# A change to a kernel

A Trainium2 kernel in raw Bass. Each change is traced through the code before it is run; then its result is given, and at the end why.

## The inputs

The reference program's inputs, by name, type and shape:

~~~text
x: float32 [16, 128, 512]
ctx_1024: float32 [16, 128, 256]
fside_BxSx2_0: float32 [16, 128, 2]
L0_xattn_Wq: float32 [512, 512]
L0_xattn_Wkv: float32 [256, 1024]
L0_xattn_Wout: float32 [512, 512]
L0_xattn_bout: float32 [512]
L0_ffn_gate_w: float32 [16, 512]
L0_ffn_bias: float32 [16]
L0_ffn_shared_w1: float32 [352, 512]
L0_ffn_shared_w3: float32 [352, 512]
L0_ffn_shared_w2: float32 [512, 352]
L0_ffn_w1: float32 [16, 352, 512]
L0_ffn_w3: float32 [16, 352, 512]
L0_ffn_w2: float32 [16, 512, 352]
~~~

## The kernel

This version passes the check below. Parts that the changes do not touch are left out, as marked.

~~~python
from contextlib import ExitStack
from math import pi
import concourse.bass as bass
from concourse import mybir
F32 = mybir.dt.float32
F16 = mybir.dt.float16
U32 = mybir.dt.uint32
I32 = mybir.dt.int32
ACT = mybir.ActivationFunctionType
ALU = mybir.AluOpType
AX_X = mybir.AxisListType.X
P = 128
B = 16
DIM, CTX_DIM = 512, 256
KC, KCC = DIM // P, CTX_DIM // P
HEADS, HD = 32, 16
PAIRS = HEADS // 2
STACK = 4 * HD
CH = 4
NCH = HEADS // CH
HALF = HEADS // 2
RING = 4
PLACED = 8
SUB = 2
# ... lines 25 to 30 left out
T = B * P
GROUPS = B * TOPK
LEAST = (T * TOPK) // (SUB * P)
TILES = LEAST + E - 1
SUBS = SUB * TILES
SHARED = B // SUB
# ... lines 37 to 40 left out
class TileSems:
    def __init__(self, sem):
        self.xT_loaded = [sem(f"xT_loaded{n}") for n in range(2)]
# ... lines 44 to 47 left out
        self.u_done = sem("u_done")
# ... lines 49 to 55 left out
def build(nc, x, ctxT, pos, wq, wkv, wo, bout, gateT, gbias, s13, s2, e13, e2, out):
    with ExitStack() as stack:
# ... lines 58 to 64 left out
        xn2T_dram = nc.dram_tensor("xn2T_dram", [T, 2 * DIM], F16, kind="Internal").ap()
        sums_dram = nc.dram_tensor("sums_dram", [HEADS, P], F32, kind="Internal").ap()
        stream = sb("stream", [P, B, DIM])
        used_twice = sb("used_twice", [P, 18 * DIM])
        wq16 = used_twice[:, 0:4 * DIM].bitcast(F16).rearrange("p (a c n) -> p a c n", a=2, c=KC)
        wkv16 = used_twice[:, 4 * DIM:8 * DIM].bitcast(F16).rearrange("p (a c n) -> p a c n", a=2, c=KCC)
        parts = used_twice[:, 8 * DIM:12 * DIM].bitcast(F16).rearrange("p (h k) -> p h k", k=STACK)
        wo16 = used_twice[:, 12 * DIM:16 * DIM].bitcast(F16).rearrange("p (a c n) -> p a c n", a=2, c=KC)
# ... lines 73 to 79 left out
        before = sb("before", [P, P], F16)
        ones16 = sb("ones16", [P, P], F16)
        carrier_dve, carrier_pool = sb("carrier_dve", [P, 1]), sb("carrier_pool", [P, 2 * SUB + 1])
# ... lines 83 to 87 left out
        ctx_sb = sb("ctx_sb", [P, 2, KCC, P])
        ctx16 = sb("ctx16", [P, 2, 2, KCC, P], F16)
# ... lines 90 to 98 left out
        vpad = used_twice_too[:, 0:4 * DIM].rearrange("p (b h d) -> p b h d", b=2, h=HEADS)
        spread16 = sb("spread16", [2 * HEADS, CH, P], F16)
# ... lines 101 to 105 left out
        sums = sb("sums", [HEADS, P])
        recip = sb("recip", [HEADS, P])
        recip16 = sb("recip16", [2 * HEADS, P], F16)
# ... lines 109 to 155 left out
        wq_in = w13[:, 0].rearrange("p c n -> p (c n)")[:, 0:KC * DIM].rearrange("p (c n) -> p c n", c=KC)
        wkv_in = w13[:, 1].rearrange("p c n -> p (c n)")[:, 0:KCC * 2 * DIM].rearrange("p (c n) -> p c n", c=KCC)
        wo_in = w2[:].rearrange("p b c n -> p (b c n)")[:, 0:KC * DIM].rearrange("p (c n) -> p c n", c=KC)
        from_at = sb("from_at", [P, 2, SUB], U32)
        to_at = sb("to_at", [P, 2, SUB], U32)
# ... lines 161 to 166 left out
        split = {0: split_in(used_twice_too[:, 0:each]), 1: split_in(used_twice[:, each:2 * each]),
                 "shared": split_in(used_twice[:, 0:each])}
        xe = sb("xe", [P, 2, 2, DIM], F16)
        xeT = sb("xeT", [P, 2, 2, KC, P], F16)
# ... lines 171 to 189 left out
        cleared = sem("cleared"); ident_ready = sem("ident_ready"); consts = sem("consts"); zeroed = sem("zeroed")
# ... lines 191 to 204 left out
        pv_done = sem("pv_done"); weighed_kept = sem("weighed_kept"); recip_step = sem("recip_step")
# ... lines 206 to 211 left out
        xn2_stored = sem("xn2_stored"); xn2T_stored = sem("xn2T_stored"); gate_done = sem("gate_done"); logits_kept = sem("logits_kept")
# ... lines 213 to 221 left out
        sems = TileSems(sem)
        out_stored = sem("out_stored"); y_added = sem("y_added")
# ... lines 224 to 226 left out
        v_part = bass.AP(by_pair.tensor, by_pair.offset, [by_pair.ap[0], [HEADS * 2 * HD, 2], [4 * HD, PAIRS], [2 * HD + 1, 2], [2, HD]])
        ones_part = bass.AP(by_pair.tensor, by_pair.offset + 1, [by_pair.ap[0], [4 * HD, 2 * PAIRS], [2 * HD - 1, 2], [2, HD]])
        q_part = parts[:, 0:HEADS].rearrange("p h (t u d) -> p h t u d", t=2, u=2)
        k_part = parts[:, HEADS:2 * HEADS]
        k_hi_part = bass.AP(k_part.tensor, k_part.offset, [k_part.ap[0], k_part.ap[1], [3 * HD, 2], [1, HD]])
        k_lo_part = k_part[:, :, HD:3 * HD].rearrange("p h (t d) -> p h t d", t=2)
        def twice_each(rows):
            return rows.rearrange("p (h o d) -> p h o d", o=1, d=HD).broadcast_to([P, HEADS, 2, HD])
# ... lines 235 to 238 left out
        def later(b, n):
            return not isinstance(b, int) or b >= n
        def pipeline(body, eng, first, last, loop_from, loops, ahead=()):
            def step(b, par):
                def on(d, part, *args):
                    if isinstance(b, int) and b + d == 0 and part in ahead:
                        return
                    if not isinstance(b, int) or 0 <= b + d < B:
                        part(b + d, (par + d) % 2, *args)
                body(b, on)
            for b in range(first, loop_from):
# ... lines 250 to 258 left out
        def pairs(body, eng, ahead=None, halves=False):
            kinds = ["shared"] * SHARED + ["routed"] * TILES + [None] * 2
            parts = [(u,) for u in range(SUB)] if halves else [()]
            def one(*args):
                for part in parts:
                    if ahead:
                        ahead(*args, *part)
                    body(*args, *part)
# ... lines 267 to 269 left out
            def one_if_used(j, *args):
                for part in parts:
                    if ahead and args[-1][2]:
                        with eng.If(count > j + (1 - SHARED)):
                            ahead(j, *args, *part)
                    body(j, *args, *part)
            def some_if_used(pairs_of):
                first, rest = pairs_of[0], pairs_of[1:]
                with eng.If(count > first[0] - SHARED):
                    one_if_used(*first)
                    if rest:
                        some_if_used(rest)
            for j in range(SHARED + 2):
                one(j, j % 2, kinds[j:j + 3])
            with eng.Fori(0, (LEAST - 4) // 2) as r:
                two(r, SHARED + 2)
            count = tile_count(eng)
            done = SHARED + LEAST - 2
            with eng.Fori(0, (TILES - 1 - LEAST) // 2) as r:
                some_if_used([(r * 2 + (done + u), u, ["routed"] * 3) for u in range(2)])
            some_if_used([(j, j % 2, kinds[j:j + 3]) for j in range(SHARED + TILES - 3, SHARED + TILES)])
            return count
        def split_no(j):
            return j - (SHARED - 2)
        assert SHARED % 2 == 0 and LEAST % 2 == 0 and TILES % 2 == 1
        @block.sync
        def _(sp):
            sp.nop().then_inc(xn2_stored, 16)
            sp.dma_start(stream[:, 0:1, :], x_t[:, 0:1, :]).then_inc(x_early, 16)
            sp.dma_start(wkv_in, wkv.rearrange("(c p) n -> p c n", p=P)).then_inc(w_kv, 16)
            sp.dma_start(ctx_sb[:, 0], ctxT[0].rearrange("(c p) t -> p c t", p=P)).then_inc(ctx_loaded, 16)
            sp.dma_start(wq_in, wq.rearrange("(c p) n -> p c n", p=P)).then_inc(w_q, 16)
# ... lines 302 to 306 left out
            sp.dma_start(wo_in, wo.rearrange("(c p) n -> p c n", p=P)).then_inc(w_o, 16)
# ... lines 308 to 313 left out
            def store_xn2T(b, par):
                sp.wait_ge(xn2T_ready, b + 1)
                if later(b, 1):
                    sp.wait_ge(xn2T_stored, b * 16)
                sp.dma_start(xn2T_dram[bass.ds(b * P, P)], xn2T[:].rearrange("p a c t -> p (a c t)")).then_inc(xn2T_stored, 16)
# ... lines 319 to 323 left out
            def turn_parts(b, par, to, ready, parts_ready, at, half):
# ... lines 325 to 327 left out
                sp.nop().then_inc(turning, 1)
                heads = slice(at + HALF * half, at + HALF * (half + 1))
                sp.dma_start_transpose(to[:, 8 * half:8 * half + 8, :], parts[:, heads, :].rearrange("p h k -> p (h k)")).then_inc(ready[half], 16)
            def store_sums(b, par):
                sp.wait_ge(weighed_kept, b * 2 + 2)
                sp.nop().then_inc(turning, 1)
                if later(b, 1):
                    sp.wait_ge(sums_loaded, b * 16)
                    sp.nop().then_inc(turning, 1)
# ... lines 337 to 344 left out
            def load_sums(b, par):
                sp.wait_ge(sums_stored, b * 32 + 32)
                sp.nop().then_inc(turning, 1)
                if later(b, 1):
                    sp.wait_ge(recip_step, b * 3 - 2)
# ... lines 350 to 352 left out
            def turn_k_parts(b, par, half):
                turn_parts(b, par, kT, kT_ready, k_parts, HEADS, half)
            def step(b, on):
# ... lines 356 to 361 left out
                on(-6, store_xn2T)
                on(-5, store_xn2)
                on(-1, turn_k_parts, 0)
                on(-1, turn_q_parts, 0)
                if isinstance(b, int) and b == B - 1:
                    sp.wait_ge(xn2T_stored, 2 * 16)
                    sp.dma_start(out[T:T + P], stream[:, 0, :]).then_inc(out_stored, 16)
                    for n in range(2):
                        sp.dma_start(xeT[:, n].rearrange("p a c t -> p (a c t)"), xn2T_dram[n * P:(n + 1) * P]).then_inc(sems.xT_loaded[n], 16)
            pipeline(step, sp, 1, B + 5, 8, (B - 2 - 8) // 2)
            def expert_of(j, kept):
                e = sp.value_load(tile_expert_i[0:1, bass.ds(j - SHARED, 1)], min_val=0, max_val=E - 1)
                new = {"cond": sp.value_load(tile_new[0:1, bass.ds(j - SHARED, 1)], min_val=0, max_val=1)} if kept else {}
                return e, new
            def load_weights(j, par, kept):
                e, new = expert_of(j, kept)
                done = split_no(j - 2) if kept else 1
                sp.wait_ge(lo13, done * KC)
                sp.dma_start(w13[:, par], e13[bass.ds(e, 1)].rearrange("o (c p) n -> p (o c) n", p=P), **new).then_inc(w13_loaded[par], 16)
# ... lines 381 to 386 stand in the diff
                    load_weights(j + 2, par, True)
            def pair(j, par, kinds):
                if kinds[0] == "shared":
                    if j in (FIRST, FIRST + 1):
                        sp.wait_ge(experts_known, 3)
# ... lines 392 to 397 stand in the diff
            sp.wait_ge(out_stored, (B + 1) * 16)
        @block.tensor
        def _(pe):
            def xn_transpose(b, par):
                pe.wait_ge(ln1_step, b * 4 + 4)
                if later(b, 1):
                    pe.wait_ge(xnT_lo, b)
                if later(b, 2):
                    pe.wait_ge(negT_ready, b - 1)
                for c in range(KC):
                    mm = pe.transpose(p_tr[:, c, :], xn[:, c * P:(c + 1) * P], ident[:])
                mm.then_inc(xnT_done, 1)
            PARTS = [(0, 0), (0, 1), (1, 0)]
            def product(to, rows, w, c, last):
                for r_part, w_part in PARTS:
                    mm = pe.matmul(to, rows[:, r_part, c, :], w[:, w_part, c, :],
                                   start=(c == 0 and r_part + w_part == 0), stop=(c == last and r_part == 1))
                return mm
            def project_q(b, par, c):
                if c == 0:
                    pe.wait_ge(xnT_lo, b + 1)
                    pe.wait_ge(turned_k, b * 3 + 3)
                    if not later(b, 1):
                        pe.wait_ge(w_lo, KCC + KC)
                mm = product(p_qk[:], xnT, wq16, c, KC - 1)
                if c == KC - 1:
                    mm.then_inc(q_done, 1)
            def project_k(b, par, c):
                if c == 0:
# ... lines 427 to 429 left out
                    else:
                        pe.wait_ge(w_lo, KCC)
                mm = product(p_qk[:], ctx16[:, par], wkv16[:, :, :, 0:DIM], c, KCC - 1)
                if c == KCC - 1:
                    mm.then_inc(k_done, 1)
            def project_v(b, par, c):
# ... lines 436 to 441 left out
                mm = product(p_v[:], ctx16[:, par], wkv16[:, :, :, DIM:2 * DIM], c, KCC - 1)
                if c == KCC - 1:
                    mm.then_inc(v_done, 1)
            def scores(b, par, cc):
# ... lines 446 to 450 left out
                elif later(b, 1):
# ... lines 452 to 464 left out
            def shifted_scores(b, par, cc):
                if cc == 0:
                    pe.wait_ge(negT_ready, b + 1)
                elif cc >= 2:
# ... lines 469 to 491 left out
            def spread_recip(b, par):
                if not later(b, 1):
                    pe.wait_ge(consts, 1)
                pe.wait_ge(recip_step, b * 3 + 3)
                for i in range(CH):
                    mm = pe.matmul(p_pv[:, i * P:(i + 1) * P], spread16[:, i, :], recip16[:], start=(i == 0), stop=(i == CH - 1), skip_group_check=True)
                mm.then_inc(spread_done, 1)
            def project_out(b, par, c):
                if c == 0:
                    pe.wait_ge(attnT_lo, b + 1)
                    if not later(b, 1):
                        pe.wait_ge(w_lo, KCC + 2 * KC)
                    last_v = B if isinstance(b, int) and b + 3 > B else b + 3
                    pe.wait_ge(v_ready, last_v)
                    if isinstance(b, int) and b + 3 > B:
                        pe.wait_ge(ln2_step, b * 5 - 4)
                mm = product(p_v[:], attnT, wo16, c, KC - 1)
                if c == KC - 1:
                    mm.then_inc(wo_done, 1)
            def xn2_transpose(b, par):
                pe.wait_ge(xn2_lo, b + 1)
                last_xn, last_neg = (min(b + 6, B), min(b + 4, B)) if isinstance(b, int) else (b + 6, b + 4)
# ... lines 514 to 530 left out
            def step(b, on):
# ... lines 532 to 550 left out
                if isinstance(b, int) and b == B + 1:
                    pe.wait_ge(turned_q, B * 3)
                    pe.wait_ge(lo13, KC)
                    gate(0, 0, 0, 0, "shared")
# ... lines 555 to 564 left out
                if isinstance(b, int) and b == B + 1:
                    pe.wait_ge(exp_ready, B * NCH)
                    up(0, 0, 0, 0, "shared")
            def rows_transpose(n, u, j):
                pe.wait_ge(sems.xe_gathered[u], (j - (SHARED - 1)) * 16)
# ... lines 570 to 572 left out
                mm.then_inc(sems.xeT_done, 1)
            def rows_by(w, p_out, at, u):
                for c in range(KC):
                    for x_part, w_part in PARTS:
                        mm = pe.matmul(p_out, xeT[:, u, x_part, c, :], w[:, w_part, c, at:at + INNER],
                                       start=(c == 0 and x_part + w_part == 0), stop=(c == KC - 1 and x_part == 1))
                return mm
            def gate(n, u, j, par, kind):
                if kind == "shared":
                    pe.wait_ge(sems.xT_loaded[u], j * 16 + 16)
                else:
                    pe.wait_ge(sems.xeT_ready, n - (B - 1))
                    pe.wait_ge(lo13, split_no(j) * KC)
                rows_by(split["shared" if kind == "shared" else par][0], p_g, 0, u).then_inc(sems.g_done, 1)
            def up(n, u, j, par, kind):
                rows_by(split["shared" if kind == "shared" else par][0], p_u, INNER, u).then_inc(sems.u_done, 1)
            def hidden_transpose(n):
                pe.wait_ge(sems.hidden_ready, n + 1)
                for c in range(len(ICH)):
                    mm = pe.transpose(p_hT[:, c * P:(c + 1) * P], hidden[:, c * P:(c + 1) * P], ident[:])
                mm.then_inc(sems.hT_done, 1)
            def down(n, u, j, par, kind):
                pe.wait_ge(sems.hT_hi, n + 1)
                pe.wait_ge(sems.hT_lo, n + 1)
                if later(n, 2):
                    pe.wait_ge(sems.y_ready, n - 1)
                if kind == "routed":
                    pe.wait_ge(lo2, split_no(j) * len(ICH))
                w = split["shared" if kind == "shared" else par][1]
# ... lines 602 to 605 left out
                mm.then_inc(sems.y_done, 1)
# ... lines 607 to 623 left out
            def pair(j, par, kinds):
                for u in range(SUB):
                    n = j * SUB + u
                    first = kinds[0] == "shared" and n == 0
                    following = (n + 1, 1, j, par, kinds[0]) if u == 0 else (n + 1, 0, j + 1, 1 - par, kinds[1])
                    if first:
# ... lines 630 to 632 left out
                    if following[-1]:
                        if not first:
                            gate(*following)
                        if kinds[0] == "shared" and n in (1, 2):
                            gate_logits(B - 3 + n, (B - 3 + n) % 2)
                        up(*following)
                    if kinds[1] == "routed":
                        rows_transpose(n + 2, u, j + 1)
                    if first:
# ... lines 642 to 645 left out
                    down(n, u, j, par, kinds[0])
                    if kinds[0] == "shared" and n in (0, 1):
                        xn2_transpose(B - 2 + n, n)
                    if kinds[0] == "shared":
# ... lines 650 to 658 left out
        def _(act):
# ... lines 660 to 697 left out
            def xn2T_copy(b, par):
                act.wait_ge(xn2T_done, b + 1)
                if later(b, 1):
                    act.wait_ge(gate_done, b)
                    act.wait_ge(xn2T_stored, b * 16)
# ... lines 703 to 716 left out
            def weights_high(to, rows, chunks, loaded):
                act.wait_ge(loaded, 16)
                for c in range(chunks):
                    act.activation(to[:, 0, c], rows[:, c], ACT.Copy, scale=W_SCALE).then_inc(w_hi, 1)
            def split_shared13():
                act.wait_ge(w_shared, 3 * 16)
                act.wait_ge(q_done, B)
                act.wait_ge(k_done, B)
                act.wait_ge(v_done, B)
                for c in range(KC):
                    act.activation(split["shared"][0][:, 0, c], w13[:, 0, c], ACT.Copy, scale=W_SCALE).then_inc(hi13, 1)
            def split_shared2():
                act.wait_ge(qT_ready[0], B * 16)
                for c, (i, k) in enumerate(ICH):
                    act.activation(split["shared"][1][0:k, 0, c], w2[0:k, 0, c], ACT.Copy, scale=W_SCALE).then_inc(hi2, 1)
# ... lines 732 to 735 left out
            weights_high(wkv16, wkv_in, KCC, w_kv)
# ... lines 737 to 741 left out
            weights_high(wq16, wq_in, KC, w_q)
            act.dma_start(stream[:, 4:B, :], x_t[:, 4:B, :]).then_inc(x_late, 16)
            act.wait_ge(zeroed, 1)
            def step(b, on):
                on(-3, exp, 0)
                on(-3, exp, 1)
                on(-3, exp, 2)
                on(-1, xnT_copy)
                on(-3, exp, 3)
                on(-4, attnT_high)
                on(-3, exp, 4)
                on(-3, exp, 5)
                on(-3, weighed_copy, 0)
                on(-3, exp, 6)
                on(-3, exp, 7)
                on(-2, v_copy)
                on(0, ctx_high)
                on(-3, weighed_copy, 1)
                on(-1, k_high)
# ... lines 761 to 766 stand in the diff
                if isinstance(b, int) and b == 4:
                    act.wait_ge(w_lo, KCC + 2 * KC)
                    act.dma_start(w13[:, 0], s13.rearrange("(c p) n -> p c n", p=P)).then_inc(w_shared, 16)
                    act.dma_start(w2[:, 0, 0:2, :], s2[0:2 * P].rearrange("(c p) n -> p c n", p=P)).then_inc(w_shared, 16)
                    act.dma_start(w2[0:ICH[2][1], 0, 2, :], s2[2 * P:INNER]).then_inc(w_shared, 16)
                if isinstance(b, int) and b == 2:
# ... lines 773 to 780 stand in the diff
                act.wait_ge(sems.xeT_done, n - (B - 1))
                act.wait_ge(sems.u_done, n - 1)
                act.copy(xeT[:, u], p_xT).then_inc(sems.xeT_ready, 1)
            def gate_act(n):
                act.wait_ge(sems.g_done, n + 1)
                if later(n, 1):
# ... lines 787 to 793 stand in the diff
                if later(n, 1):
                    act.wait_ge(sems.y_done, n)
                act.copy(hiddenT[:, 0], p_hT.rearrange("p (c t) -> p c t", t=P)).then_inc(sems.hT_hi, 1)
            def w13_high(j, par, c):
                if c == 0:
                    if isinstance(j, int) and j == SHARED:
                        act.wait_ge(table_made, 1)
                    act.wait_ge(w13_loaded[par], (j - SHARED - par) * 8 + 16)
                    act.wait_ge(sems.u_done, (j - 1) * SUB)
                act.activation(split[par][0][:, 0, c], w13[:, par, c], ACT.Copy, scale=W_SCALE).then_inc(hi13, 1)
            def w2_high(j, par, c):
                if c == 0:
                    act.wait_ge(w2_loaded[par], (j - SHARED - par) * 16 + 32)
# ... lines 807 to 816 stand in the diff
            def pair(j, par, kinds):
                n = j * SUB
                split_next = kinds[1] == "routed"
                first, second = (kinds[0] == "shared" and j == at for at in range(2))
                if first:
                    gate_act(n + 1)
                hT_high(n)
                if split_next:
                    w13_high(j + 1, 1 - par, 0)
                    w13_high(j + 1, 1 - par, 1)
                if first:
                    xn2_high(B - 2, 0)
                    keep_logits(B - 3, 1)
                    xn2T_copy(B - 2, 0)
                else:
                    gate_act(n + 1)
                if second:
                    keep_logits(B - 1, 1)
                    scores_of_experts()
# ... lines 836 to 844 stand in the diff
                    xn2_high(B - 1, 1)
                if split_next:
                    w2_high(j + 1, 1 - par, 0)
                    w2_high(j + 1, 1 - par, 1)
                if kinds[1]:
                    gate_act(n + 2)
                if first:
                    keep_logits(B - 2, 0)
# ... lines 853 to 861 stand in the diff
        def _(dve):
            def ln(step, per, at, b, rows, stats, mv, rstd_ready, rstd, to, part):
                base = b * per + at
                if part == "stats":
                    dve.bn_stats(stats[:], rows).then_inc(step, 1)
                    dve.wait_ge(step, base + 1)
                    dve.memset(carrier_dve[:], 0.0)
                    dve.bn_aggr(mv[:], stats[:]).then_inc(step, 1)
                    dve.wait_ge(step, base + 2)
                    dve.tensor_scalar(mv[:, 1:2], mv[:, 1:2], EPS, None, ALU.add).then_inc(step, 1)
                else:
                    dve.wait_ge(rstd_ready, b + 1)
                    dve.tensor_scalar(to, rows, mv[:, 0:1], rstd[:, 0:1], ALU.subtract, ALU.mult).then_inc(step, 1)
            def row(b):
                return stream[:, bass.ds(b, 1), :].rearrange("p o d -> p (o d)")
            def ln1_stats(b, par):
                if not later(b, 2):
                    dve.wait_ge(x_early, b * 16 + 16)
                elif not later(b, 4):
                    dve.wait_ge(x_next, 16)
                else:
                    dve.wait_ge(x_late, 16)
                ln(ln1_step, 4, 0, b, row(b), stats1, mv1, rstd1_ready, rstd1, xn[:], "stats")
            def ln1_norm(b, par):
                if later(b, 1):
                    dve.wait_ge(xnT_done, b)
                ln(ln1_step, 4, 0, b, row(b), stats1, mv1, rstd1_ready, rstd1, xn[:], "norm")
            def ln2_stats(b, par):
                dve.wait_ge(ln2_step, b * 5 + 1)
                dve.memset(carrier_dve[:], 0.0)
                ln(ln2_step, 5, 1, b, row(b), stats2, mv2, rstd2_ready, rstd2, xn2[:, par, :], "stats")
            def ln2_norm(b, par):
                if later(b, 2):
                    dve.wait_ge(xn2_lo, b - 1)
                ln(ln2_step, 5, 1, b, row(b), stats2, mv2, rstd2_ready, rstd2, xn2[:, par, :], "norm")
            def xnT_low(b, par):
# ... lines 898 to 904 stand in the diff
                dve.wait_ge(wo_done, b + 1)
                dve.wait_ge(bias_added, b + 1)
                dve.scalar_tensor_tensor(row(b), p_v[:], 1 / W_SCALE, row(b), ALU.mult, ALU.add).then_inc(ln2_step, 1)
            def turn(rows, at, b, done, turned, kept):
                dve.wait_ge(done, b + 1)
                if later(b, 1):
                    dve.wait_ge(kept, b)
                cos_b = cos_t[:, bass.ds(b, 1), :].broadcast_to([P, HEADS, HD])
                dve.tensor_tensor(rot[:, at:at + DIM].rearrange("p (h d) -> p h d", d=HD), rows.rearrange("p (h d) -> p h d", d=HD), cos_b, ALU.mult).then_inc(turned, 1)
                r4 = rows.rearrange("p (h r two) -> p h r two", two=2, r=ROT)
                s4 = swp[:, at:at + DIM].rearrange("p (h r two) -> p h r two", two=2, r=ROT)
                t4 = sin_t[:, bass.ds(b, 1), :].rearrange("p o (r two) -> p o r two", two=2)
                for side in range(2):
                    dve.tensor_tensor(s4[:, :, :, side], r4[:, :, :, 1 - side], t4[:, :, :, side].broadcast_to([P, HEADS, ROT]), ALU.mult).then_inc(turned, 1)
            def q_turn(b, par):
                turn(p_qk[:], 0, b, q_done, turned_q, q_parts)
            def k_turn(b, par):
                turn(p_qk[:], DIM, b, k_done, turned_k, k_parts)
            def row_max(b, par, c):
                dve.wait_ge(scored, b * (NCH // 2) + (c // 2 + 1))
                if c == 0 and later(b, 1):
                    dve.wait_ge(negT_done, b)
                at = CH * (c // 2)
                dve.tensor_reduce(negmax[:, c % 2, at:at + CH], p_scored(c)[:].rearrange("p (h t) -> p h t", t=P),
                                  AX_X, ALU.max, negate=True).then_inc(max_ready, 1)
            def neg_copy(b, par):
                dve.wait_ge(negT_done, b + 1)
                if later(b, 1):
                    dve.wait_ge(shifted, b * (NCH // 2))
                dve.tensor_copy(negmaxT[:], p_neg).then_inc(negT_ready, 1)
            def sums_invert(b, par):
                dve.wait_ge(sums_loaded, b * 16 + 16)
                dve.reciprocal(recip[:], sums[:]).then_inc(recip_step, 1)
# ... lines 938 to 944 stand in the diff
                dve.wait_ge(values_moved, b * 32 + 32)
                dve.wait_ge(spread_done, b + 1)
                if later(b, 1):
                    dve.wait_ge(attnT_lo, b)
                dve.tensor_tensor(attn[:], p_pv[:].rearrange("p (c t) -> p c t", t=P), values[:], ALU.mult).then_inc(attn_ready, 1)
            def w2_low(to, par, c):
                k = ICH[c][1]
                dve.scalar_tensor_tensor(to[1][0:k, 1, c], w2[0:k, par, c], W_SCALE, to[1][0:k, 0, c],
                                         ALU.mult, ALU.subtract).then_inc(lo2, 1)
            def w13_low(to, par, c):
                dve.scalar_tensor_tensor(to[0][:, 1, c], w13[:, par, c], W_SCALE, to[0][:, 0, c],
                                         ALU.mult, ALU.subtract).then_inc(lo13, 1)
            def split_shared13(chunks):
                dve.wait_ge(w_shared, 3 * 16)
                for c in chunks:
                    dve.wait_ge(hi13, c + 1)
                    w13_low(split["shared"], 0, c)
            def split_shared2():
                for c in range(len(ICH)):
                    dve.wait_ge(hi2, c + 1)
                    w2_low(split["shared"], 0, c)
            dve.memset(negmax[:], 0.0)
            dve.memset(hidden[:], 0.0)
            dve.memset(ones_part, 1 / W_SCALE).then_inc(zeroed, 1)
            dve.wait_ge(x_early, 16)
            ln1_stats(0, 0)
            ln1_norm(0, 0)
            dve.wait_ge(pos_loaded, 16)
            half = ROT // 2
            for p in range(2):
                for i in range(half):
                    last = dve.tensor_scalar(angle[:, :, p * half + i], pos_sb[:, :, p], 10000.0 ** (-i / half), None, ALU.mult)
            last.then_inc(trig, 1)
            dve.wait_ge(trig, 1)
            dve.tensor_scalar(turns[:], angle[:], 1 / (2 * pi), ROUND, ALU.mult, ALU.add).then_inc(trig, 1)
            dve.wait_ge(trig, 2)
            dve.tensor_scalar(turns[:], turns[:], -ROUND, -2 * pi, ALU.add, ALU.mult).then_inc(trig, 1)
            dve.wait_ge(trig, 3)
            dve.tensor_tensor(turns[:], turns[:], angle[:], ALU.add).then_inc(rot_setup, 1)
            dve.wait_ge(rot_setup, 1)
            dve.tensor_scalar(angle[:], turns[:], 3.1415925, -3.1415925, ALU.min, ALU.max).then_inc(rot_setup, 1)
            dve.wait_ge(rot_setup, 2)
# ... lines 987 to 993 stand in the diff
            sin_p = sin_t[:].rearrange("p b (r two) -> p b r two", two=2)
            dve.tensor_scalar(cos_p[:, :, :, 1], cos_p[:, :, :, 0], 1 / W_SCALE, None, ALU.mult)
            dve.tensor_scalar(sin_p[:, :, :, 0], sin_p[:, :, :, 1], -1 / W_SCALE, None, ALU.mult).then_inc(tables_ready, 1)
            dve.wait_ge(tables_ready, 1)
# ... lines 998 to 1007 stand in the diff
                on(0, ln1_norm)
                on(-2, row_max, 0)
                on(-2, row_max, 1)
                on(-5, ln2_norm)
                on(-2, row_max, 2)
                on(-2, row_max, 3)
# ... lines 1014 to 1031 stand in the diff
            def hidden_make(n):
                dve.wait_ge(sems.act_ready, n + 1)
                dve.wait_ge(sems.u_done, n + 1)
                if later(n, 1):
                    dve.wait_ge(sems.hT_done, n)
                dve.tensor_tensor(hidden[:, 0:INNER], p_u, act_g[:], ALU.mult).then_inc(sems.hidden_ready, 1)
            def hT_low(n):
                dve.wait_ge(sems.hT_hi, n + 1)
                dve.tensor_tensor(hiddenT[:, 1], p_hT.rearrange("p (c t) -> p c t", t=P), hiddenT[:, 0], ALU.subtract).then_inc(sems.hT_lo, 1)
            def y_take(n, u, j, par, kind):
                dve.wait_ge(sems.y_done, n + 1)
                if kind == "shared":
                    if not later(n, 1):
                        dve.wait_ge(out_stored, 16)
                    dve.scalar_tensor_tensor(row(n), p_y[u][:], W_SCALE ** -2, row(n), ALU.mult, ALU.add).then_inc(sems.y_ready, 1)
                else:
                    q = n - B
                    if later(j, SHARED + 2):
                        dve.wait_ge(y_added, (j - (SHARED + 1)) * (SUB * 16))
                    dve.tensor_scalar(ye[:, par, u], p_y[u][:], gate_at[:, bass.ds(q, 1)], None, ALU.mult).then_inc(sems.y_ready, 1)
# ... lines 1052 to 1092 left out
            def tiles_make():
                dve.wait_ge(counted, 1)
                rows = SUB * P
# ... lines 1096 to 1107 left out
            def slots_make():
                then(dve.scalar_tensor_tensor(work[:], each_e(first_slot[:], GROUPS), float(SUB * P), p_rank, ALU.mult, ALU.add))
# ... lines 1110 to 1123 left out
            def gates_of(part):
                to, of = ((number_at[:, :, 1, :], gate_hi), (gate_lo_at, gate_lo))[part]
                then(dve.tensor_tensor(to, in_sub[:], each_sub(of), ALU.mult))
                if part == 1:
                    dve.nop().then_inc(placed, 1)
# ... lines 1129 to 1147 left out
            def beside(n, part):
                for do, *args in routing_work.get((n, part), ()):
                    do(*args)
            def w13_next(j, par, chunks):
                for c in chunks:
                    dve.wait_ge(hi13, split_no(j) * KC - (KC - 1 - c))
                    w13_low(split[par], par, c)
            def w2_next(j, par, chunks):
                for c in chunks:
                    dve.wait_ge(hi2, split_no(j) * len(ICH) - (len(ICH) - 1 - c))
                    w2_low(split[par], par, c)
            def pair(j, par, kinds):
                for u, split_next, before_hidden, after_hidden in ((0, w13_next, (0, 1), (2, 3)), (1, w2_next, (0, 1), (2,))):
                    n = j * SUB + u
                    hT_low(n)
                    if kinds[0] == "shared" and n == 1:
                        ln2_norm(B - 1, 1)
                    if kinds[1] == "routed":
                        split_next(j + 1, 1 - par, before_hidden)
                    if kinds[0] == "shared":
                        beside(n, 0)
                    if u == 0 or kinds[1]:
                        hidden_make(n + 1)
                    if kinds[0] == "shared" and n == 0:
                        residual(B - 1, 1)
                        ln2_stats(B - 1, 1)
                    if kinds[1] == "routed":
                        split_next(j + 1, 1 - par, after_hidden)
                    if kinds[0] == "shared":
                        beside(n, 1)
                    y_take(n, u, j, par, kinds[0])
            pairs(pair, dve)
        @block.gpsimd
        def _(pool):
# ... lines 1182 to 1193 left out
            pool.memset(ident16[:], 0.0).then_inc(cleared, 1)
            pool.wait_ge(cleared, 3)
            for m in (ident, ident16):
                pool.affine_select(out=m[:], in_=m[:], compare_op=ALU.not_equal, fill=1.0, base=0,
                                   pattern=[[-1, P]], channel_multiplier=1).then_inc(cleared, 1)
            pool.wait_ge(cleared, 5)
            pool.nop().then_inc(ident_ready, 1)
            rstd1_make(0, 0)
            ctx_low(0, 0)
            pool.dma_start(bout_sb[:], bout.partition_broadcast(P)).then_inc(w_bout, 16)
            pool.memset(before[:], 1.0).then_inc(cleared, 1)
            pool.memset(ones16[:], 1.0).then_inc(cleared, 1)
            pool.memset(spread16[:], 0.0).then_inc(cleared, 1)
            pool.memset(one_e[:], 1.0).then_inc(cleared, 1)
            pool.iota(row_no[:], [[1, P]], base=0, channel_multiplier=0, allow_small_or_imprecise_dtypes=True).then_inc(cleared, 1)
            pool.iota(token_no[:], [[P, B], [0, TOPK]], base=-T, channel_multiplier=1, allow_small_or_imprecise_dtypes=True).then_inc(cleared, 1)
            pool.iota(expert_no[:], [[1, E]], base=0, channel_multiplier=0, allow_small_or_imprecise_dtypes=True).then_inc(cleared, 1)
            pool.iota(tile_no[:], [[1, SUBS]], base=0, channel_multiplier=0, allow_small_or_imprecise_dtypes=True).then_inc(cleared, 1)
            pool.iota(spare_no[:], [[0, SUBS]], base=0, channel_multiplier=1, allow_small_or_imprecise_dtypes=True).then_inc(cleared, 1)
# ... lines 1213 to 1225 stand in the diff
                if not later(b, 1):
                    pool.wait_ge(w_bout, 16)
                pool.wait_ge(ln1_step, b * 4 + 4)
                pool.tensor_tensor(row(b), row(b), bout_sb[:], ALU.add).then_inc(bias_added, 1)
            def q_low(b, par):
                pool.wait_ge(q_hi, b + 1)
                pool.tensor_tensor(q_part[:, :, :, 1, :], twice_each(rot[:, 0:DIM]), q_part[:, :, :, 0, :], ALU.subtract).then_inc(q_parts, 1)
            def k_low(b, par):
                pool.wait_ge(k_hi, b + 1)
                pool.tensor_tensor(k_lo_part, twice_each(rot[:, DIM:2 * DIM]), k_hi_part, ALU.subtract).then_inc(k_parts, 1)
            def q_sum(b, par):
                pool.wait_ge(turned_q, b * 3 + 3)
                pool.tensor_tensor(rot[:, 0:DIM], rot[:, 0:DIM], swp[:, 0:DIM], ALU.add).then_inc(q_rot, 1)
            def k_sum(b, par):
                pool.wait_ge(turned_k, b * 3 + 3)
                pool.tensor_tensor(rot[:, DIM:2 * DIM], rot[:, DIM:2 * DIM], swp[:, DIM:2 * DIM], ALU.add).then_inc(k_rot, 1)
            def attnT_low(b, par):
                pool.wait_ge(attnT_hi, b + 1)
                pool.tensor_tensor(attnT[:, 1], attn[:], attnT[:, 0], ALU.subtract).then_inc(attnT_lo, 1)
            def xn2_low(b, par):
                pool.wait_ge(xn2_hi, b + 1)
                pool.tensor_tensor(xn2_parts[:, par, 1], xn2[:, par], xn2_parts[:, par, 0], ALU.subtract).then_inc(xn2_lo, 1)
            def step(b, on):
                on(-2, k_low)
                on(-2, q_sum)
                on(-6, xn2_low)
                on(-2, q_low)
                on(-1, k_sum)
                on(-4, attnT_low)
                on(0, rstd1_make)
# ... lines 1256 to 1261 stand in the diff
                pool.tensor_copy(from_at[:, par, u:u + 1], from_rows[:, bass.ds(q, 1)]).then_inc(from_copied, 1)
                pool.wait_ge(from_copied, q + 1)
                if later(j, SHARED + 1):
                    pool.wait_ge(sems.xeT_done, (j - SHARED) * SUB + (u - 1))
                pool.tensor_tensor(carrier_pool[:, u:u + 1], minus_half[:], minus_half[:], ALU.mult)
                pool.indirect_dma_start(out=xe[:, u].rearrange("p a d -> p (a d)"), out_offset=None, in_=xn2_dram,
                                        in_offset=bass.IndirectOffsetOnAxis(ap=from_at[:, par, u:u + 1], axis=0)).then_inc(sems.xe_gathered[u], 16)
            def ahead(j, par, kinds, u):
                if kinds[0] == "routed" and kinds[2]:
                    gather(j + 2, par, u)
            def add_rows(j, par, u):
                q = (j - SHARED) * SUB + u
# ... lines 1274 to 1281 stand in the diff
            def pair(j, par, kinds, u):
                if kinds[0] == "shared":
                    if j == SHARED - 2:
                        if u == 0:
                            pool.wait_ge(table_ready, 2)
                            pool.wait_ge(xn2_stored, B * 16 + 16)
                        gather(SHARED, 0, u)
                    if j == SHARED - 1:
                        gather(SHARED + 1, 1, u)
                        if u:
                            pool.wait_ge(out_stored, (B + 1) * 16)
                else:
                    add_rows(j, par, u)
            used = pairs(pair, pool, ahead=ahead, halves=True)
            pool.wait_ge(y_added, used * (SUB * 16))
            pool.tensor_tensor(carrier_pool[:, 2 * SUB:2 * SUB + 1], minus_half[:], minus_half[:], ALU.mult)
def kernel(**inputs):
    import numpy as np
    import concourse.bacc as bacc
# ... lines 1301 to 1322 left out
~~~

## The check

Each version is built for the chip and then run in the instruction-level simulator with its race detector on. The run must end, and the outputs must be finite and agree with the reference within bounds. A version can fail by a data race, a semaphore race, a deadlock, NaN or inf, wrong values, a read of memory that it has not written, or a refusal by the build. The simulator fills memory that was never written with NaN and refuses most reads of bytes that still belong to an earlier tile. The race detector takes semaphore waits and drains, with what follows from them, as order. Queue order serves between TensorE's matmuls and transposes, except in the row-tile case below; on another engine it does not order a compute instruction's write after an earlier compute instruction's read, whatever the distance. It also counts as data races, when nothing orders them, two engines on one PSUM bank and 32-partition quadrant, reads included; two matmuls from different row tiles of one tiling mode into one bank and quadrant; and two Pool instructions in which different Q7 cores both read or both write the same 16 partitions, the cores being counted from each operand's start partition. A wait on an engine's compute instruction covers its earlier compute instructions. Most reads of SBUF or PSUM bytes last written under another tensor's name are refused, padding included.

## Change 1, to the kernel above

~~~diff
--- before.py
+++ after.py
@@ -381,6 +381,9 @@
                 sp.wait_ge(lo2, done * len(ICH))
                 sp.dma_start(w2[:, par, 0:2, :], e2[bass.ds(e, 1), 0:2 * P].rearrange("o (c p) n -> p (o c) n", p=P), **new).then_inc(w2_loaded[par], 16)
                 sp.dma_start(w2[0:ICH[2][1], par, 2, :], e2[bass.ds(e, 1), 2 * P:INNER].rearrange("o p n -> (o p) n"), **new).then_inc(w2_loaded[par], 16)
+            def load_rows(n, u):
+                sp.wait_ge(sems.u_done, n - 1)
+                sp.dma_start(xeT[:, u].rearrange("p a c t -> p (a c t)"), xn2T_dram[n * P:(n + 1) * P]).then_inc(sems.xT_loaded[u], 16)
             FIRST = SHARED // 2
             def ahead(j, par, kinds):
                 if kinds[0] == "routed" and kinds[2]:
@@ -392,6 +395,8 @@
                         load_weights(j - FIRST + SHARED, par, False)
                     for u in range(SUB):
                         n = j * SUB + u
+                        if 4 <= n + 3 < B:
+                            load_rows(n + 3, 1 - u)
                         sp.wait_ge(sems.y_ready, n + 1)
                         sp.dma_start(out[n * P:(n + 1) * P], stream[:, n, :]).then_inc(out_stored, 16)
             pairs(pair, sp, ahead=ahead)
@@ -761,6 +766,8 @@
                 if isinstance(b, int) and b == B + 2:
                     gate_act(0)
                 on(-6, xn2T_copy)
+                if isinstance(b, int) and b == B + 1:
+                    split_shared13()
                 on(-6, keep_logits)
                 on(-5, xn2_high)
                 on(-1, q_high)
@@ -773,8 +780,6 @@
                     weights_high(wo16, wo_in, KC, w_o)
                     act.wait_ge(w_late, 2 * 16)
                     act.activation(gate16[:, 0], gate_sb[:], ACT.Copy, scale=W_SCALE).then_inc(gate_parts, 1)
-                if isinstance(b, int) and b == B + 1:
-                    split_shared13()
                 if isinstance(b, int) and b == B + 2:
                     split_shared2()
             def xeT_copy(n, u):
@@ -787,7 +792,12 @@
                     act.wait_ge(sems.hidden_ready, n)
                 act.activation(act_g[:], p_g, ACT.Silu, scale=1 / W_SCALE).then_inc(sems.act_ready, 1)
             pipeline(step, act, 0, B + 2, 8, (B - 8) // 2, ahead=[ctx_high, xnT_copy])
+            def load_rows(n, u):
+                act.wait_ge(sems.u_done, n - 1)
+                act.wait_ge(xn2T_stored, (n + 1) * 16)
+                act.dma_start(xeT[:, u].rearrange("p a c t -> p (a c t)"), xn2T_dram[n * P:(n + 1) * P]).then_inc(sems.xT_loaded[u], 16)
             xn2T_copy(B - 3, 1)
+            load_rows(2, 0)
             attnT_high(B - 1, 1)
             def hT_high(n):
                 act.wait_ge(sems.hT_done, n + 1)
@@ -807,10 +817,6 @@
                     act.wait_ge(sems.y_done, (j - 1) * SUB)
                 k = ICH[c][1]
                 act.activation(split[par][1][0:k, 0, c], w2[0:k, par, c], ACT.Copy, scale=W_SCALE).then_inc(hi2, 1)
-            def load_rows(n, u):
-                act.wait_ge(sems.u_done, n - 1)
-                act.wait_ge(xn2T_stored, (n + 1) * 16)
-                act.dma_start(xeT[:, u].rearrange("p a c t -> p (a c t)"), xn2T_dram[n * P:(n + 1) * P]).then_inc(sems.xT_loaded[u], 16)
             def scores_of_experts():
                 act.wait_ge(logits_kept, B)
                 act.activation(score[:], logits[:], ACT.Exp, scale=-1.0).then_inc(gate_exp, 1)
@@ -836,9 +842,9 @@
                 if split_next:
                     w13_high(j + 1, 1 - par, 2)
                     w13_high(j + 1, 1 - par, 3)
-                if kinds[1] == "shared":
-                    load_rows(n + 2, 0)
-                elif kinds[1]:
+                if first:
+                    load_rows(n + 3, 1)
+                if kinds[1] and kinds[1] != "shared":
                     xeT_copy(n + 2, 0)
                 hT_high(n + 1)
                 if first:
@@ -853,9 +859,7 @@
                     xn2T_copy(B - 1, 1)
                 if split_next:
                     w2_high(j + 1, 1 - par, 2)
-                if kinds[1] == "shared":
-                    load_rows(n + 3, 1)
-                elif kinds[1]:
+                if kinds[1] and kinds[1] != "shared":
                     xeT_copy(n + 3, 1)
             pairs(pair, act)
         @block.vector
@@ -898,7 +902,7 @@
                 dve.wait_ge(xnT_hi, b + 1)
                 dve.tensor_tensor(xnT[:, 1], p_tr[:], xnT[:, 0], ALU.subtract).then_inc(xnT_lo, 1)
             def weights_low(to, rows, chunks, before_them):
-                for c in range(chunks):
+                for c in chunks:
                     dve.wait_ge(w_hi, before_them + c + 1)
                     dve.scalar_tensor_tensor(to[:, 1, c], rows[:, c], W_SCALE, to[:, 0, c], ALU.mult, ALU.subtract).then_inc(w_lo, 1)
             def residual(b, par):
@@ -938,7 +942,7 @@
                 dve.wait_ge(recip_step, b * 3 + 1)
                 if later(b, 1):
                     dve.wait_ge(spread_done, b)
-                dve.tensor_copy(recip16[0:HEADS], recip[:]).then_inc(recip_step, 1)
+                dve.tensor_tensor(recip16[0:HEADS], recip[:], recip[:], ALU.max).then_inc(recip_step, 1)
                 dve.wait_ge(recip_step, b * 3 + 2)
                 dve.tensor_tensor(recip16[HEADS:2 * HEADS], recip[:], recip16[0:HEADS], ALU.subtract).then_inc(recip_step, 1)
             def normalise(b, par):
@@ -987,7 +991,7 @@
             dve.scalar_tensor_tensor(turns[:], angle[:], -1.0, angle[:], ALU.mult, ALU.min).then_inc(rot_setup, 1)
             dve.wait_ge(rot_setup, 3)
             dve.tensor_scalar(turns[:], turns[:], pi / 2, None, ALU.add).then_inc(trig, 1)
-            weights_low(wkv16, wkv_in, KCC, 0)
+            weights_low(wkv16, wkv_in, range(KCC), 0)
             xnT_low(0, 0)
             dve.wait_ge(sines, 2)
             cos_p = cos_t[:].rearrange("p b (r two) -> p b r two", two=2)
@@ -998,10 +1002,13 @@
             dve.tensor_scalar(cos_p[:, :, :, 0], cos_p[:, :, :, 0], 1 / W_SCALE, None, ALU.mult)
             dve.tensor_scalar(sin_p[:, :, :, 1], sin_p[:, :, :, 1], 1 / W_SCALE, None, ALU.mult).then_inc(tables_ready, 1)
             dve.wait_ge(tables_ready, 2)
-            weights_low(wq16, wq_in, KC, KCC)
+            weights_low(wq16, wq_in, range(2), KCC)
             k_turn(0, 0)
+            weights_low(wq16, wq_in, range(2, KC), KCC)
             def step(b, on):
                 on(-4, normalise)
+                if isinstance(b, int) and b == B + 2:
+                    split_shared13(range(2, KC))
                 on(-1, xnT_low)
                 on(0, ln1_stats)
                 on(-5, ln2_stats)
@@ -1014,18 +1021,18 @@
                 on(-1, q_turn)
                 on(-2, row_max, 4)
                 on(-2, row_max, 5)
+                if isinstance(b, int) and b == B + 1:
+                    split_shared13(range(0, 2))
                 on(-2, row_max, 6)
                 on(-2, row_max, 7)
                 on(-4, residual)
                 on(-2, neg_copy)
                 on(-3, sums_invert)
                 on(0, k_turn)
-                if isinstance(b, int) and b == 3:
-                    weights_low(wo16, wo_in, KC, KCC + KC)
+                if isinstance(b, int) and b == 2:
+                    weights_low(wo16, wo_in, range(KC), KCC + KC)
                     dve.wait_ge(gate_parts, 1)
                     dve.scalar_tensor_tensor(gate16[:, 1], gate_sb[:], W_SCALE, gate16[:, 0], ALU.mult, ALU.subtract).then_inc(gate_parts, 1)
-                if isinstance(b, int) and b == B + 1:
-                    split_shared13(range(KC))
                 if isinstance(b, int) and b == B + 2:
                     split_shared2()
             pipeline(step, dve, 0, B + 2, 8, (B - 8) // 2, ahead=[ln1_stats, ln1_norm, xnT_low, k_turn])
@@ -1213,13 +1220,12 @@
             pool.wait_ge(cleared, 14)
             pool.affine_select(out=before[:], in_=before[:], compare_op=ALU.is_gt, fill=0.0, base=0,
                                pattern=[[1, P]], channel_multiplier=-1).then_inc(cleared, 1)
-            for part in range(2):
+            def spread_make(part):
                 for i in range(CH):
                     to = spread16[:, i, :].rearrange("p (n d e) -> p n d e", d=HD, e=2)
                     pool.affine_select(out=to, in_=to, compare_op=ALU.not_equal, fill=1 / W_SCALE, base=-i - part * HEADS,
                                        pattern=[[-4, 4], [0, HD], [-HEADS // 2, 2]], channel_multiplier=1).then_inc(cleared, 1)
                 pool.wait_ge(cleared, 19 + 4 * part)
-            pool.nop().then_inc(consts, 1)
             def row(b):
                 return stream[:, bass.ds(b, 1), :].rearrange("p o d -> p (o d)")
             def bias_add(b, par):
@@ -1256,6 +1262,10 @@
                 on(-5, rstd2_make)
                 on(0, ctx_low)
                 on(-2, bias_add)
+                if isinstance(b, int) and b in (1, 2):
+                    spread_make(b - 1)
+                if isinstance(b, int) and b == 2:
+                    pool.nop().then_inc(consts, 1)
             pipeline(step, pool, 0, B + 5, 8, (B - 8) // 2, ahead=[rstd1_make, ctx_low])
             def gather(j, par, u):
                 q = (j - SHARED) * SUB + u
@@ -1274,8 +1284,8 @@
                 pool.tensor_copy(to_at[:, par, u:u + 1], to_rows[:, bass.ds(q, 1)]).then_inc(to_copied, 1)
                 pool.wait_ge(to_copied, q + 1)
                 pool.wait_ge(sems.y_ready, j * SUB + (u + 1))
-                if u or later(j, SHARED + 1):
-                    pool.wait_ge(y_added, q * 16)
+                if later(j, SHARED + 1):
+                    pool.wait_ge(y_added, (j - SHARED) * (SUB * 16))
                 pool.tensor_tensor(carrier_pool[:, SUB + u:SUB + u + 1], minus_half[:], minus_half[:], ALU.mult)
                 pool.indirect_dma_start(out=out, out_offset=bass.IndirectOffsetOnAxis(ap=to_at[:, par, u:u + 1], axis=0),
                                         in_=ye[:, par, u], in_offset=None, compute_op=ALU.add).then_inc(y_added, 16)
~~~

### Trace

1. Hunks in order.
 - sync: a new `load_rows`, issued from the SP queue, without the `xn2T_stored` wait of the scalar version. It is called as `load_rows(n + 3, 1 - u)` for 4 <= n+3 < B (xeT, xn2T_dram, `u_done`, `xT_loaded`).
 - scalar: `split_shared13()` moves earlier in step B+1. `load_rows` is defined earlier and used only for tiles 2 and 3.
 - vector: `weights_low` takes a range. `recip16` high half comes from a max instead of a copy. wq16 is split around `k_turn(0, 0)`. wo16 low parts move from step 3 to step 2. `split_shared13` is cut into chunks 0-1 (step B+1) and 2-3 (step B+2).
 - gpsimd: `spread_make` and the `consts` increment move into steps 1 and 2.
 - gpsimd: `add_rows` waits for `(j - SHARED) * (SUB * 16)` on `y_added`, and not at all for j = SHARED.

2. SP `load_rows`, slot reuse. For n=1, u=1: tile 4 into xeT[:,0], with `sp.wait_ge(sems.u_done, 3)`, so ups 0, 1 and 2 are complete. Tile 2 was the last reader of slot 0, so the overwrite is ordered. For n=2: tile 5 into slot 1 after `u_done` 4, which covers tile 3. For n=12, u=0: tile 15 into slot 1 after `u_done` 14, which covers tile 13. The gates precede their ups on the in-order TensorE. Slots are correct.

3. `xT_loaded` counts. `gate` waits `j * 16 + 16`. Slot 0 receives tiles 0 (SP), 2 (scalar), 4 and on (SP); tile 4's wait is 48. Could two loads of one slot be in flight together? Tile 4 is issued after `u_done` 3, and up(2) follows a gate that waited for tile 2's load. So each count is met by one set of increments.

4. Progress of these loads. SP iteration n needs `u_done` n+2, that is up(n+1). TensorE issues `up(*following)` for n+1 before `down(n)`, and SP already waits on `y_ready` n+1 in that iteration. No cycle is formed here.

5. Who orders the DRAM read after the DRAM write? The rows are written by `sp.dma_start(xn2T_dram[bass.ds(b * P, P)], ...).then_inc(xn2T_stored, 16)`, preceded by `sp.wait_ge(xn2T_stored, b * 16)` for b >= 1. For b=15 that wait is 240, so SP knows stores 0 to 14 have landed. Tiles 4 to 14 are therefore safe to read on SP.

6. Tile 15: the store of rows 1920 to 2047 is issued by SP at step B+5 (`on(-6, store_xn2T)`), raising `xn2T_stored` to 256. Does a later wait reach 256? The old scalar `load_rows(15, 1)` waited `(n + 1) * 16` = 256; that call is gone. The remaining scalar calls wait 48 and 64. `xn2T_copy` waits `b * 16`, at most 240. The step at B-1 waits 32. SP's new load waits only `u_done`.

7. Could `u_done` 14 or `y_ready` 12 imply it indirectly? Their chain runs through TensorE ups, gates with `xT_loaded`, and the vector engine's `y_take`, which waits `out_stored` 16 for the spare rows. `experts_known` at j = 4, 5 rests on the logits, taken from the SBUF copy rather than xn2T_dram. Gpsimd waits `xn2_stored`, the semaphore of a different tensor. None of the printed waits observes the completion of store 15.

8. Does sharing the SP queue close it? The Trainium skill (DMA: Bandwidth & Descriptors) says two DMAs through one engine or queue are not ordered in completion, and that a DMA reading what an earlier one wrote must wait on its semaphore. So tile 15's read of xn2T_dram and store 15's write are unordered on every schedule, however far apart in time.

9. `add_rows`, first routed pair j = SHARED = 8. u=0 and u=1 both issue an accumulating `indirect_dma_start(out=out, ...)` with no `y_added` wait between. For j=9 both wait 32, and so again overlap each other. Can their rows coincide? Tokens in one expert's tile look distinct, but `spare_no` is `[[0, SUBS]]` with `channel_multiplier=1`: the padding number depends on the partition only, the same for both sub-tiles. How `to_rows` is assembled is left out; if padding rows go to T+p, an expert ending within the first 128 rows sends both halves to the same spare rows. The skill page on DMA says overlapping accumulates lose additions and need the semaphore. A second possible data race.

10. The `y_added` counts stay sound: pair j issues only after all 32 * (j-8) increments have arrived, so no wait is met by a mixture.

11. `spread_make`: `cleared` 15 after `before`, 19 after part 0 at step 1, 23 after part 1 at step 2; `consts` follows the wait for 23. spread16's printed reader waits `consts` 1, and `spread_recip(0)` depends on sums from later steps. Closed for the printed waits.

12. Vector weights: `k_turn(0, 0)` needs `k_done` 1, and of `w_lo` `project_k(0)` needs only KCC = 2, already issued. The four wq16 chunks still give `w_lo` 6 for `project_q`. wo16 low at step 2 follows `w_hi` from the scalar step 2, whose printed needs (`q_high(1)`, `k_high(1)`) come from vector work earlier in step 2 or before. No cycle appears.

13. `recip16[0:HEADS]` as max(recip, recip) writes the same rounded fp16 values, both inputs in SBUF partitions 0-31; the `recip_step` counts are unchanged.

14. `split_shared13`: each half waits `w_shared` 48 and `hi13` c+1, and the scalar half still waits `q_done`, `k_done` and `v_done` at B. `gate(0)` on TensorE in step B+1 now needs `lo13` 4 from vector step B+2, after `normalise(B-2)`, which needs `spread_done` 15. Where `spread_recip(B-2)` stands relative to that gate is in left-out lines, so a hang is not established.

15. Weighing: tile 15's load against store 15 is unordered on every schedule and comes before the routed pairs; the overlapping accumulates add a possible race in DRAM; a hang rests on unseen lines. The forecast is a data race, expected on the last 128 rows of xn2T_dram.

Verdict before the run: it fails with a data race (chance of passing: 5 in 100).

### Result

The version failed with a data race.

~~~text
RaceCondition: Single-core race (core 0)
READ(out) without proper synchronization with prior op WRITE(out) that updates y_added to 80, but this READ only waited on y_added >= 64. Both are SDMA packets (numbered per (queue, engine) ring, over the whole run, in the order their producers registered them): prior is packet #14 on SWDGE queue 0 (qPoolDynamic) engine 0; current is packet #16 on SWDGE queue 0 (qPoolDynamic) engine 0: same ring (engine 0), but no packet from #14 up to (not including) #16 carries DMB, and a bit on the later packet itself orders nothing before it. Remedy: DMB on the earlier packet (or one between them) if the p [cut]
Prior Instruction I-8874 :  PL DMACopy out=[dt.float32@out_set:[[512, 2176], [1, 512]]] in=[dt.float32@prob_set:[[2048, 128], [1, 512]], dt.uint32@to_at_set:[[4, 128], [1, 1]], R[Pool_last_index_8872]] queue=qPoolDynamic mode=Copy oob_is_err=True cce_op=AluOpType.add single_packet=False ant_dge_precooked=False  update:S[y_added]+=16
Current Instruction I-8903 :  PL DMACopy out=[dt.float32@out_set:[[512, 2176], [1, 512]]] in=[dt.float32@prob_set+512:[[2048, 128], [1, 512]], dt.uint32@to_at_set+1:[[4, 128], [1, 1]], R[Pool_last_index_8901]] queue=qPoolDynamic mode=Copy oob_is_err=True cce_op=AluOpType.add single_packet=False ant_dge_precooked=False  update:S[y_added]+=16
~~~

## Trying a fix

Step 9 found this. I-8874 is j = 10, u = 0: q = 4, raising `y_added` to 80. I-8903 is u = 1, which waited 64 where q * 16 = 80. The cut message blames this missing wait. Steps 6 to 8 name another dropped DMA wait, `xn2T_stored`; that is restored too.

~~~diff
--- before.py
+++ after.py
@@ -384,4 +384,5 @@
             def load_rows(n, u):
                 sp.wait_ge(sems.u_done, n - 1)
+                sp.wait_ge(xn2T_stored, (n + 1) * 16)
                 sp.dma_start(xeT[:, u].rearrange("p a c t -> p (a c t)"), xn2T_dram[n * P:(n + 1) * P]).then_inc(sems.xT_loaded[u], 16)
             FIRST = SHARED // 2
@@ -1285,6 +1286,6 @@
                 pool.wait_ge(to_copied, q + 1)
                 pool.wait_ge(sems.y_ready, j * SUB + (u + 1))
-                if later(j, SHARED + 1):
-                    pool.wait_ge(y_added, (j - SHARED) * (SUB * 16))
+                if u or later(j, SHARED + 1):
+                    pool.wait_ge(y_added, q * 16)
                 pool.tensor_tensor(carrier_pool[:, SUB + u:SUB + u + 1], minus_half[:], minus_half[:], ALU.mult)
                 pool.indirect_dma_start(out=out, out_offset=bass.IndirectOffsetOnAxis(ap=to_at[:, par, u:u + 1], axis=0),
~~~

Each accumulate now waits for all q earlier ones, so I-8903 waits 80. The q increments were issued earlier by the same engine, so no cycle or mixed count arises. SP's added wait, at most 256, is met by stores already issued before the pairs, themselves chained by `b * 16`. The remaining risk is a fault the race hid, such as another race in the moved work; the message's reaching j = 10 makes an early hang unlikely. Chance of passing: 88 in 100.

The patched version passed the check.

The run confirms that with `q * 16` awaited the race is gone; the patched version was not run on a chip. The patch cures the fault and gives up the overlap of the two halves' accumulates, undoing that hunk alone. The added `xn2T_stored` wait was not tested alone; at tile 15 it orders nothing that `gate`'s `xT_loaded` wait for tile 4 had not ordered. If only spare rows are shared, separate spare rows per half would likely keep the overlap.

## Why change 1 failed

The deciding rule is the one that the Trainium skill's page "DMA: Bandwidth & Descriptors" gives: accumulates on the same bytes can lose additions, even on one ring, unless the earlier semaphore is awaited. Before the change a count per DMA protected these lines. The hazard is real on a chip, not run; whether it harms the result depends on whether the shared rows are only spare rows past T, which the printed lines do not settle.

The trace in hindsight. The forecast of a data race was right, but its leading cause was not the reported one. Step 9 found the real lines, as a possible second race.

Step 8, "unordered on every schedule", is false, and so is step 7's "None of the printed waits observes the completion of store 15". `gate` for tile 4 waits `xT_loaded[0]` 48, and SP issues that load after store 15, likewise over 128 rows and so over the same 16 SDMA engines. By the page named above, a DMA's semaphore write lands only after every earlier write from its engine, so that wait covers store 15, and `u_done` 14 carries the order back to SP. The patch's wait for 256 is therefore a safeguard.

Step 15 is false for the same reason where it repeats "unordered on every schedule", and it is false in "expected on the last 128 rows of xn2T_dram": the message names `out`.

Step 9's spare-row overlap rested on left-out lines and fits the message without being proved. Step 14's open hang is settled for the simulator: the patched version keeps that split and ends.

To carry over. When a wait between accumulating DMAs is dropped or its count is coarsened, check whether two DMAs that it no longer orders can name the same destination bytes; if they can, the later one must be ordered after the earlier one's full increment.
